# A change to a kernel

A Trainium2 kernel in raw Bass. Each change is traced through the code before it is run; then its result is given, and at the end why.

## The inputs

From the reference program:

~~~python
kernel_name = 'mk_conv_attn_hybrid_d2_conv_nchw256_r2_5ba38e'
~~~

The reference program's inputs, by name, type and shape:

~~~text
x: float32 [2, 128, 32, 32]
L0_conv_wq: float32 [128, 128]
L0_conv_bq: float32 [128]
L0_conv_wk: float32 [128, 128]
L0_conv_bk: float32 [128]
L0_conv_wv: float32 [128, 128]
L0_conv_bv: float32 [128]
L0_conv_gamma: float32 [128]
L0_conv_beta: float32 [128]
L1_attn_Wqkv: float32 [128, 3072]
L1_attn_bqkv: float32 [3072]
L1_attn_W0: float32 [1024, 128]
L1_attn_b0: float32 [128]
L1_ffn_Wr: float32 [128, 8]
L1_ffn_br: float32 [8]
L1_ffn_W1: float32 [8, 128, 256]
L1_ffn_b1: float32 [8, 256]
L1_ffn_W2: float32 [8, 256, 128]
L1_ffn_b2: float32 [8, 128]
L1_ffn_gamma: float32 [128]
L1_ffn_beta: float32 [128]
~~~

## The kernel

This version passes the check below. Parts that the changes do not touch are left out, as marked.

~~~python
from contextlib import ExitStack
import concourse.bass as bass
# ... lines 3 to 8 stand in the diff
AX_X = mybir.AxisListType.X
P = 128
NEG = -1.0e30
BIG = 3.0e38
def build(nc, t):
    x_in, out = t["x"], t["out"]
    B, C, H, W = x_in.shape
    HW = H * W
    N = B * HW
    assert C == P and W == 32 and B == 2
    GN_SIZE = C // 32
    UNROLL = 4
    CONV_ITERS = N // P // UNROLL
    CHUNKS = HW // P
    D = C
    HEADS = t["L1_attn_Wqkv"].shape[1] // (3 * D)
    GROUP_AT = [0]
    for r in range(3):
        GROUP_AT.append(GROUP_AT[-1] + (HW - r + 2) // 3)
    SCORE_SCALE = float(D) ** -0.5
    TILES = HW // P
# ... lines 30 to 34 left out
    def segments(section, image):
        first_row = (2 * section + image) * HW
        pieces = []
        for r in range(3):
            lo, hi = GROUP_AT[r], GROUP_AT[r + 1]
            cuts = [lo] + [c for c in (512,) if lo < c < hi] + [hi]
            for a, b in zip(cuts, cuts[1:]):
                pieces.append((a, b - a, (first_row + r) % 3, (first_row + r) // 3 + a - lo))
        return pieces
    def groups(section, image):
        first_row = (2 * section + image) * HW
        return [(GROUP_AT[r], GROUP_AT[r + 1], (first_row + r) % 3, (first_row + r) // 3) for r in range(3)]
    ctx = ExitStack()
    with ctx:
        def sb(name, shape, dt=F32):
            return ctx.enter_context(nc.sbuf_tensor(name, shape, dt))
        def sem(name):
            return ctx.enter_context(nc.semaphore(name))
        ps = ctx.enter_context(nc.psum_tensor("ps", [P, 8 * 512], F32))
        def bank(n, lo=0, hi=512, rows=P):
            return ps[0:rows, n * 512 + lo:n * 512 + hi]
        def slot(n, lo=0, hi=1024):
            return ps[:, n * 1024 + lo:n * 1024 + hi]
        ident = sb("ident", [P, P])
        ident_b = sb("ident_b", [P, P], BF16)
# ... lines 60 to 62 left out
        head_sel = sb("head_sel", [3 * HEADS, HEADS, P], BF16)
        x = sb("x", [P, N])
        conv_w = sb("conv_w", [P, 3, C])
        conv_wT = sb("conv_wT", [P, 3, C])
# ... lines 67 to 70 left out
        VEC = {n: cols[:, i:i + 1] for i, n in enumerate(
# ... lines 72 to 75 left out
        wqkv = sb("wqkv", [P, 3, D, HEADS])
        bqkv = sb("bqkv", [P, 3, HEADS])
        bqkv_q = sb("bqkv_q", [P, 3, HEADS])
        w0 = sb("w0", [P, HEADS, D])
        w1 = sb("w1", [P, E, FF])
        w2 = sb("w2", [P, E, FC, D])
        wr = sb("wr", [P, E])
        br = sb("br", [1, E])
        xg = sb("xg", [P, N])
        keys = sb("keys", [P, N])
        centred, squares = xg, keys
        vtok = sb("vtok", [P, 2, CHUNKS, C])
        conv_o = sb("conv_o", [P, N])
        x1 = sb("x1", [P, N])
        xn = sb("xn", [P, N])
        diagonals = sb("diagonals", [P, N])
        sd = sb("sd", [P, N // P])
# ... lines 93 to 113 stand in the diff
        diag_all = sb("diag_all", [P, HEADS * 2 * TILES])
        nmax_all = sb("nmax_all", [P, HEADS * 2 * TILES])
        sum_all = sb("sum_all", [P, HEADS * 2 * TILES])
# ... lines 117 to 119 left out
        aT = sb("aT", [3 * HEADS, 2, HW], BF16)
        vb = sb("vb", [P, 3, HEADS])
        vb_rest = sb("vb_rest", [P, 3, HEADS])
        vb3 = sb("vb3", [P, 3, 3, 3, HEADS], BF16)
# ... lines 124 to 130 stand in the diff
        mb = sb("mb", [P, 2])
# ... lines 132 to 141 left out
        mask_in = sem("mask_landed")
        conv_w_in, rows_in, wqkv_in, w0_in, ffn_in = (sem(n) for n in (
            "conv_w_landed", "rows_landed", "wqkv_landed", "w0_landed", "ffn_landed"))
        out_sem = sem("out_stored")
        consts, ident_made = sem("consts"), sem("ident_made")
        pool_step, dve_step, act_step = sem("pool_step"), sem("dve_step"), sem("act_step")
        gn_stats, gn_mean, gn_q, gn_var, gn_aff = (sem(n) for n in (
            "gn_stats", "gn_mean", "gn_q", "gn_var", "gn_aff"))
# ... lines 150 to 162 stand in the diff
            "fold_staged", "fold_T_ps", "fold_T_sb", "fold_m_ps", "fold_m_sb"))
        vb_ps, vb_sb, vbT_ps, vbT_sb = (sem(n) for n in ("vb_ps", "vb_sb", "vbT_ps", "vbT_sb"))
        def ln_sems(k):
# ... lines 166 to 173 stand in the diff
        v_staged = [sem(f"v_staged{p}") for p in range(2)]
        v_used = [sem(f"v_used{p}") for p in range(2)]
        ab_ps = [sem(f"ab_ps{b}") for b in range(2)]
        xs_sb = [sem(f"xs_sb{b}") for b in range(2)]
        xs_used = [sem(f"xs_used{b}") for b in range(2)]
        t1_ready, t1_beta = sem("t1_ready"), sem("t1_beta")
        mb_ready, lg_ps, r_in, r_exp = (sem(n) for n in ("mb_ready", "logits_ps", "r_in", "r_exp"))
# ... lines 181 to 186 stand in the diff
            second = [("score", 1, n) for n in range(TILES)]
            if not last:
                second[3:3] = [("next keys", 0, 0), ("next queries", 0, 0)]
            return jobs + second
        PRE = 2
        PER_HEAD = 2 * TILES + 4
        SLOTS = 4
        block = ctx.enter_context(nc.Block())
        @block.sync
        def _(sp):
# ... lines 197 to 203 stand in the diff
                         t["L1_attn_bqkv"].rearrange("(j d h) -> d j h", j=3, h=HEADS)).then_inc(wqkv_in, 16)
            sp.dma_start(w1[:, :, :], t["L1_ffn_W1"].rearrange("e c f -> c e f")).then_inc(ffn_in, 16)
            sp.dma_start(w2[:, :, :, :],
                         t["L1_ffn_W2"].rearrange("e (g f) c -> f e g c", f=P)).then_inc(ffn_in, 16)
            sp.dma_start(wr[:, :], t["L1_ffn_Wr"]).then_inc(ffn_in, 16)
            sp.dma_start(br[:, :], t["L1_ffn_br"].rearrange("(a e) -> a e", a=1)).then_inc(ffn_in, 16)
            of = out.rearrange("b c h w -> c b (h w)")
            for n in range(4):
                sp.wait_ge(out_ready, n + 1)
                b, half = n // 2, n % 2
# ... lines 214 to 217 left out
        def _(pool):
            g = nc.gpsimd
            count = [0]
            def step(inst):
                inst.then_inc(pool_step, 1)
                count[0] += 1
                pool.wait_ge(pool_step, count[0])
# ... lines 225 to 239 left out
            for part in range(3):
                inst = g.affine_select(out=head_sel[:, :, :], in_=head_sel[:, :, :], compare_op=ALU.not_equal,
                                       fill=1.0, base=-part * HEADS, pattern=[[-1, HEADS], [0, P]],
                                       channel_multiplier=1)
                if part < 2:
                    step(inst)
# ... lines 246 to 258 stand in the diff
                    g.tensor_copy(xv[:, b, lo:hi], xn[:, tok:tok + hi - lo]).then_inc(xv_ready, 1)
            def head(h, last):
# ... lines 261 to 284 stand in the diff
                    e = pool.value_load(top_i[0:1, b, k:k + 1], min_val=0, max_val=E - 1)
                    g.tensor_copy(w1s[:, b, k, :], w1[:, bass.ds(e, 1), :].rearrange("p o f -> p (o f)"))\
                        .then_inc(w1_ready, 1)
        @block.scalar
        def _(act):
# ... lines 290 to 305 left out
            a.activation(xg[:, HW:N], x[:, HW:N], ACT.Identity,
                         scale=st[:, 18:19], bias=st[:, 20:21]).then_inc(xg_ready[1], 1)
            act.wait_ge(cols_sb, 1)
            for n in range(4):
# ... lines 310 to 341 stand in the diff
            for n in range(4):
                a.activation(conv_o[:, n * 512:(n + 1) * 512], conv_o[:, n * 512:(n + 1) * 512], ACT.Relu,
                             scale=st[:, 30:31], bias=st[:, 31:32]).then_inc(bn_relu, 1)
# ... lines 345 to 351 left out
                a.activation(sd[:, :], sd[:, :], ACT.Sqrt).then_inc(LN[k]["sqrt"], 1)
# ... lines 353 to 389 stand in the diff
                act.wait_ge(aT_ps, b + 1)
                a.copy(aT[:, b, :], bank(6 + b, rows=3 * HEADS).bitcast(BF16)[:, 0:HW]).then_inc(aT_sb, 1)
# ... lines 392 to 394 left out
            a.activation(x1[:, :], t1[:, :], ACT.Identity, bias=VEC["L1_ffn_beta"]).then_inc(t1_beta, 1)
# ... lines 396 to 402 left out
            for n in range(8):
                b, half, k = n // 4, n // 2 % 2, n % 2
# ... lines 405 to 417 left out
        def _(pe):
# ... lines 419 to 438 left out
            for n in range(2 * CHUNKS):
                last = mm(bank(n // 4, (n % 4) * P, (n % 4 + 1) * P), xg[:, n * P:(n + 1) * P],
                          conv_wT[:, 2, :], start=True, stop=True)
                if n % 4 == 3:
                    last.then_inc(v_ps, 1)
# ... lines 444 to 495 stand in the diff
            pe.wait_ge(vb_sb, 1)
            vbank = bank(7, rows=3 * HEADS).bitcast(BF16)
            for q in range(3):
                for half, js in ((0, (0, 1, 2)),):
                    for j in js:
                        n = 3 * q + j
                        tgt = (vbank if n < 8 else bank(6, rows=3 * HEADS).bitcast(BF16))
# ... lines 503 to 522 left out
            variances(0, 4)
# ... lines 524 to 561 stand in the diff
                    last = nc.tensor.transpose(tgt[:, n * P:(n + 1) * P],
                                               a3[:, b * TILES + n, :, :].rearrange("p a h -> p (a h)"), ident_b[:, :])
                last.then_inc(aT_ps, 1)
            pe.wait_ge(aT_sb, 2)
            for b in range(2):
                opened = set()
                for at, n, j, _ in segments(2, b):
                    for q in range(3):
                        first = at // 512 not in opened
                        opened.add(at // 512)
# ... lines 572 to 594 stand in the diff
            variances(1, 0)
# ... lines 596 to 604 left out
            def hidden(n):
                b, half, k = n // 4, n // 2 % 2, n % 2
# ... lines 607 to 635 left out
        def _(dve):
            v = nc.vector
            count = [0]
            def step(inst):
                inst.then_inc(dve_step, 1)
                count[0] += 1
                dve.wait_ge(dve_step, count[0])
# ... lines 643 to 668 left out
            v.tensor_scalar(xg[:, 0:HW], x[:, 0:HW], st[:, 17:18], st[:, 19:20],
                            ALU.mult, ALU.add).then_inc(xg_ready[0], 1)
            vflat = vtok[:, :, :, :].rearrange("p b n c -> p (b n c)")
# ... lines 672 to 702 stand in the diff
            dve.wait_ge(dve_step, count[0])
            step(v.bn_aggr(st[:, 24:26], bn6[:, :, :]))
            v.tensor_scalar(st[:, 26:27], st[:, 25:26], 1e-5, None, ALU.add).then_inc(bn_eps, 1)
# ... lines 706 to 716 left out
            for part in range(3):
                src = vb if part != 1 else vb_rest
# ... lines 719 to 744 left out
            def scale(k, var_bank, spread_bank, out_to):
# ... lines 746 to 749 left out
                for i in range(N // P):
                    inst = v.tensor_scalar(diagonals[:, i * P:(i + 1) * P], ident[:, :], sd[:, i:i + 1], None,
                                           ALU.mult)
                    if i % 4 == 3:
                        inst.then_inc(LN[k]["diag"], 1)
                for c in range(4):
                    dve.wait_ge(LN[k]["spread"], c + 1)
                    v.tensor_tensor(out_to[:, c * 512:(c + 1) * 512], centred[:, c * 512:(c + 1) * 512],
                                    bank(spread_bank + c), ALU.mult).then_inc(LN[k]["out"], 1)
# ... lines 759 to 790 stand in the diff
# ... lines 791 to 797 left out
# ... lines 798 to 809 stand in the diff
                    lo, hi = GROUP_AT[r], GROUP_AT[r + 1]
                    v.scalar_tensor_tensor(t1[:, b * HW + r:(b + 1) * HW:3], slot(b, lo, hi), VEC["L1_attn_b0"],
# ... lines 812 to 897 left out
def kernel(**inputs):
# ... lines 899 to 904 left out
    for name in _INS:
        a = np.ascontiguousarray(inputs[name])
        arrays[f"in_{name}"] = a
        tensors[name] = nc.dram_tensor(f"in_{name}", a.shape, mybir.dt.from_np(a.dtype), kind="ExternalInput").ap()
    tensors["out"] = nc.dram_tensor("out_0", inputs["x"].shape, F32, kind="ExternalOutput").ap()
    _, _, h, w = inputs["x"].shape
    pair = np.arange(h * w * 49)
    row = pair // 49 // w + pair % 49 // 7 - 3
    col = pair // 49 % w + pair % 49 % 7 - 3
# ... lines 914 to 917 left out
    tensors["neighbours"] = nc.dram_tensor("neighbours", mask.shape, BF16, kind="ExternalInput").ap()
# ... lines 919 to 921 left out
~~~

## The check

Each version is built for the chip and then run in the instruction-level simulator with its race detector on. The run must end, and the outputs must be finite and agree with the reference within bounds. A version can fail by a data race, a semaphore race, a deadlock, NaN or inf, wrong values, a read of memory that it has not written, or a refusal by the build. The simulator fills memory that was never written with NaN and refuses most reads of bytes that still belong to an earlier tile.

## Change 1, to the kernel above

~~~diff
--- before.py
+++ after.py
@@ -3,6 +3,7 @@
 from concourse import mybir
 F32 = mybir.dt.float32
 BF16 = mybir.dt.bfloat16
+F32R = mybir.dt.float32r
 U32 = mybir.dt.uint32
 ALU = mybir.AluOpType
 ACT = mybir.ActivationFunctionType
@@ -93,21 +94,23 @@
         st = sb("st", [P, 64])
         bn6 = sb("bn6", [P, 4, 6])
         conv_q = sb("conv_q", [P, UNROLL, P])
-        scratch = sb("scratch", [P, 2, UNROLL * HW])
-        probs, probsT = (scratch[:, i, :].rearrange("p (u k) -> p u k", u=UNROLL) for i in range(2))
-        late = scratch[:, :, :].rearrange("p a k -> p (a k)")
+        with ExitStack() as early:
+            probs = early.enter_context(nc.sbuf_tensor("probs", [P, UNROLL, HW], F32))
+            probsT = early.enter_context(nc.sbuf_tensor("probsT", [P, UNROLL, HW], F32))
+        with ExitStack() as middle:
+            kT_hi, kT_lo, qT_hi, qT_lo = (
+                middle.enter_context(nc.sbuf_tensor(n, [P, 2, HW], F32R)) for n in ("kT_hi", "kT_lo", "qT_hi", "qT_lo"))
+        late_buf = sb("late", [P, 4 * N])
+        late = late_buf[:, :]
         negmax = sb("negmax", [P, UNROLL])
         maxima = sb("maxima", [P, UNROLL])
         psums = sb("psums", [P, UNROLL])
         precip = sb("precip", [P, UNROLL])
         otok = sb("otok", [P, UNROLL, C])
-        w_head = sb("w_head", [P, 3, D])
+        w_head = sb("w_head", [P, 2, 3, D])
         w_headT = sb("w_headT", [P, 3, D])
         fold = sb("fold", [P, HEADS, 3, D])
-        kq = sb("kq", [P, 2, 2, HW])
-        kT, qT = kq[:, 0, :, :], kq[:, 1, :, :]
-        neighbours = kq[:, :, :, :].rearrange("p a b n -> p (a b n)").bitcast(BF16)\
-            .rearrange("p (i k) -> p i k", k=HW)
+        neighbours = sb("neighbours_sb", [P, TILES, HW], BF16)
         exps = sb("exps", [P, 2, HW], BF16)
         diag_junk = sb("diag_junk", [P, P])
         diag8 = sb("diag8", [P, 2, TILES])
@@ -124,7 +127,7 @@
         vbT = sb("vbT", [3 * HEADS, 3, 3, P], BF16)
         xv = sb("xv", [P, 2, HW])
         xs = late[:, 3 * N:4 * N].rearrange("p (b n) -> p b n", b=2)
-        fold_h = sb("fold_h", [P, 2, 3, D])
+        fold_h = w_head
         sel_h = sb("sel_h", [3 * HEADS, 2, P], BF16)
         xs_flat = xs[:, :, :].rearrange("p b n -> p (b n)")
         t1 = late[:, 0:N]
@@ -150,13 +153,10 @@
         xg_ready = [sem(f"xg_ready{b}") for b in range(2)]
         wT_ps, wT_sb, cols_ps, cols_sb = (sem(n) for n in ("wT_ps", "wT_sb", "cols_ps", "cols_sb"))
         k_ps, k_sb, v_ps, v_sb = (sem(n) for n in ("k_ps", "k_sb", "v_ps", "v_sb"))
-        def per_tile(name):
-            return [sem(f"{name}{u}") for u in range(UNROLL)]
         cq_ps, cq_sb, cs_ps, cg_sb, cm_sb, ce_sb, ct_ps, ct_sb, co_ps, co_sb, cx_ps, cr_sb = (
             sem(n) for n in ("cq_ps", "cq_sb", "cs_ps", "cg_sb", "cm_sb", "ce_sb",
                              "ct_ps", "ct_sb", "co_ps", "co_sb", "cx_ps", "cr_sb"))
-        cx_sb = per_tile("cx_sb")
-        cmax_sb = sem("cmax_sb")
+        cx_sb, cmax_sb = sem("cx_sb"), sem("cmax_sb")
         gn_eps, gn_root, bn_eps, bn_root = (sem(n) for n in ("gn_eps", "gn_root", "bn_eps", "bn_root"))
         bn_aff, bn_relu, x1_ready = sem("bn_aff"), sem("bn_relu"), sem("x1_ready")
         f_stage, f_T_ps, f_T_sb, f_m_ps, f_m_sb = (sem(n) for n in (
@@ -166,8 +166,9 @@
             return {n: sem(f"ln{k}_{n}") for n in (
                 "mean", "centred", "square", "var", "eps", "sqrt", "diag", "spread", "out")}
         LN = [ln_sems(k) for k in range(3)]
-        staged, job_ps, job_done, tile_maxed, diag_full, diag_saved = (sem(n) for n in (
-            "w_head_staged", "job_ps", "job_done", "tile_maxed", "diag_full", "diag_saved"))
+        hi_ready, split_done = sem("hi_ready"), sem("split_done")
+        staged, job_ps, exp_done, tile_maxed, diag_full, diag_saved = (sem(n) for n in (
+            "w_head_staged", "job_ps", "exp_done", "tile_maxed", "diag_full", "diag_saved"))
         bq_ready = sem("bq_ready")
         a_exp, a_sum, a3_ready, aT_ps, aT_sb = (sem(n) for n in ("a_exp", "a_sum", "a3_ready", "aT_ps", "aT_sb"))
         xv_ready = sem("xv_ready")
@@ -181,6 +182,27 @@
         idx_ready, w1_ready, w2_ready = sem("idx_ready"), sem("w1_ready"), sem("w2_ready")
         h_ps, h_sb, y_ps, u_ready = (sem(n) for n in ("h_ps", "h_sb", "y_ps", "u_ready"))
         out_ready = sem("out_ready")
+        def conv_tile(it, u, lag):
+            v = (u - lag) % UNROLL
+            start = (u - lag) // UNROLL * UNROLL
+            if isinstance(it, int):
+                n = it * UNROLL + start + v
+                return (n, v) if 0 <= n < N // P else None
+            return it * UNROLL + (start + v), v
+        def conv_row(it, u, lag):
+            return it * (UNROLL // 2) + ((u - lag) // UNROLL * (UNROLL // 2) + (u - lag) % UNROLL // 2)
+        def at_row(it, u, lag, size):
+            row = conv_row(it, u, lag)
+            return slice(row * size, (row + 1) * size) if isinstance(it, int) else bass.ds(row * size, size)
+        def in_loop(eng, first, end, body, *tail):
+            for i in range(first):
+                body(i)
+            with eng.Fori(first, end) as i:
+                body(i)
+            for i in tail:
+                body(i)
+        def at_head(h):
+            return slice(h, h + 1) if isinstance(h, int) else bass.ds(h, 1)
         def head_jobs(last):
             jobs = [("score", 0, n) for n in range(TILES)]
             jobs[3:3] = [("keys", 1, 0), ("queries", 1, 0)]
@@ -197,7 +219,7 @@
             xf = x_in.rearrange("b c h w -> c b (h w)")
             for b in range(2):
                 sp.dma_start(x[:, b * HW:(b + 1) * HW], xf[:, b, :]).then_inc(x_in_sem[b], 16)
-            sp.dma_start(neighbours, t["neighbours"].rearrange("(i p) k -> p i k", p=P)).then_inc(mask_in, 16)
+            sp.dma_start(neighbours[:, :, :], t["neighbours"].rearrange("(i p) k -> p i k", p=P)).then_inc(mask_in, 16)
             sp.dma_start(wqkv[:, :, :, :],
                          t["L1_attn_Wqkv"].rearrange("c (j d h) -> c j d h", j=3, h=HEADS)).then_inc(wqkv_in, 16)
             sp.dma_start(bqkv[:, :, :],
@@ -246,13 +268,22 @@
                 else:
                     inst.then_inc(consts, 1)
             pool.wait_ge(wqkv_in, 32)
-            with pool.Fori(0, HEADS) as h:
-                pool.wait_ge(f_T_ps, h)
-                g.tensor_copy(w_head[:, :, :], wqkv[:, :, :, bass.ds(h, 1)].rearrange("p j d o -> p j (d o)"))\
+            def stage_fold(h):
+                if not (isinstance(h, int) and h == 0):
+                    pool.wait_ge(f_T_ps, h)
+                g.tensor_copy(w_head[:, 0, :, :], wqkv[:, :, :, at_head(h)].rearrange("p j d o -> p j (d o)"))\
                     .then_inc(f_stage, 1)
+            in_loop(pool, 1, HEADS, stage_fold)
             g.tensor_scalar(bqkv_q[:, :, :], bqkv[:, :, :], SCORE_SCALE, None, ALU.mult).then_inc(bq_ready, 1)
             pool.wait_ge(f_T_ps, HEADS)
-            g.tensor_copy(w_head[:, :, :], wqkv[:, :, :, 0]).then_inc(staged, 1)
+            def stage(h):
+                src = wqkv[:, :, :, at_head(h)].rearrange("p j d o -> p j (d o)")
+                g.tensor_copy(w_head[:, 0, :, :], src).then_inc(staged, 1)
+                pool.wait_ge(bq_ready, 1)
+                pool.wait_ge(staged, h * 2 + 1)
+                g.tensor_scalar(w_head[:, 1, :, :], w_head[:, 0, :, :], SCORE_SCALE, None, ALU.mult)\
+                    .then_inc(staged, 1)
+            stage(0)
             pool.wait_ge(LN[0]["out"], 4)
             for b in range(2):
                 for lo, hi, _, tok in groups(2, b):
@@ -261,24 +292,24 @@
                 for b in range(2):
                     if b == 0 and not last:
                         pool.wait_ge(job_ps, PRE + h * PER_HEAD + 5)
-                        g.tensor_copy(w_head[:, :, :], wqkv[:, :, :, bass.ds(h + 1, 1)]
-                                      .rearrange("p j d o -> p j (d o)")).then_inc(staged, 1)
+                        stage(h + 1)
                     pool.wait_ge(diag_full, h * 2 + b + 1)
                     if last:
                         dst = diag_all[:, (2 * h + b) * TILES:(2 * h + b + 1) * TILES]
                     else:
                         dst = diag_all[:, bass.ds(h * (2 * TILES) + b * TILES, TILES)]
                     g.tensor_copy(dst, diag8[:, b, :]).then_inc(diag_saved, 1)
-            with pool.Fori(0, HEADS - 1) as h:
-                head(h, False)
-            head(HEADS - 1, True)
-            with pool.Fori(0, HEADS // 2) as h2:
+            in_loop(pool, 1, HEADS - 1, lambda h: head(h, isinstance(h, int) and h == HEADS - 1), HEADS - 1)
+            def stage_values(h2):
                 for p in range(2):
-                    pool.wait_ge(v_used[p], h2)
-                    g.tensor_copy(fold_h[:, p, :, :], fold[:, bass.ds(h2 * 2 + p, 1), :, :]
+                    if not (isinstance(h2, int) and h2 == 0):
+                        pool.wait_ge(v_used[p], h2)
+                    pair = h2 * 2 + p
+                    g.tensor_copy(sel_h[:, p, :], head_sel[:, at_head(pair), :].rearrange("p o m -> p (o m)"))\
+                        .then_inc(v_staged[p], 1)
+                    g.tensor_copy(fold_h[:, p, :, :], fold[:, at_head(pair), :, :]
                                   .rearrange("p o j d -> p (o j) d")).then_inc(v_staged[p], 1)
-                    g.tensor_copy(sel_h[:, p, :], head_sel[:, bass.ds(h2 * 2 + p, 1), :]
-                                  .rearrange("p o m -> p (o m)")).then_inc(v_staged[p], 1)
+            in_loop(pool, 1, HEADS // 2, stage_values)
             pool.wait_ge(idx_ready, 2)
             for b in range(2):
                 for k in range(TOPK):
@@ -310,32 +341,38 @@
                 act.wait_ge(k_ps, n + 1)
                 a.activation(keys[:, n * 512:(n + 1) * 512], bank(4 + n), ACT.Identity,
                              bias=VEC["L0_conv_bk"]).then_inc(k_sb, 1)
-            with act.Fori(0, CONV_ITERS) as it:
+            def conv_step(it):
                 for u in range(UNROLL):
-                    act.wait_ge(cq_ps, it * UNROLL + (u + 1))
-                    a.activation(conv_q[:, u, :], slot(u, 0, P), ACT.Identity,
-                                 bias=VEC["L0_conv_bq"]).then_inc(cq_sb, 1)
-                for u in range(UNROLL):
-                    act.wait_ge(cm_sb, it * UNROLL + (u + 1))
-                    act.wait_ge(cr_sb, it * UNROLL)
-                    a.activation(probs[:, u, :], probs[:, u, :], ACT.Exp, bias=negmax[:, u:u + 1],
-                                 accum_out=psums[:, u:u + 1]).then_inc(ce_sb, 1)
-                for u in range(UNROLL):
-                    act.wait_ge(ct_ps, it * UNROLL + (u + 1))
-                    act.wait_ge(co_ps, it * UNROLL)
-                    a.copy(probsT[:, u, :], slot(u)).then_inc(ct_sb, 1)
-                for u in range(UNROLL):
-                    act.wait_ge(cx_ps, it * UNROLL + (u + 1))
-                    at = (u // 2) * HW + (u % 2) * P
-                    a.activation(conv_o[:, bass.ds(it * (2 * P) + at, P)], slot(u, 0, P), ACT.Identity,
-                                 bias=VEC["L0_conv_bv"]).then_inc(cx_sb[u], 1)
-            with act.Fori(0, HEADS) as h:
+                    exponentiate(it, u)
+                    if conv_tile(it, u, 4):
+                        n, v = conv_tile(it, u, 4)
+                        act.wait_ge(cx_ps, n + 1)
+                        a.activation(conv_o2[:, v % 2, at_row(it, u, 4, P)], slot(v, 0, P), ACT.Identity,
+                                     bias=VEC["L0_conv_bv"]).then_inc(cx_sb, 1)
+                    if conv_tile(it, u, 2):
+                        n, v = conv_tile(it, u, 2)
+                        act.wait_ge(ct_ps, n + 1)
+                        a.copy(probsT[:, v, :], slot(v)).then_inc(ct_sb, 1)
+                    if conv_tile(it, u, 0):
+                        n, v = conv_tile(it, u, 0)
+                        act.wait_ge(cq_ps, n + 1)
+                        a.activation(conv_q[:, v, :], slot(v, 0, P), ACT.Identity,
+                                     bias=VEC["L0_conv_bq"]).then_inc(cq_sb, 1)
+            def exponentiate(it, u):
+                if conv_tile(it, u, 2):
+                    n, v = conv_tile(it, u, 2)
+                    act.wait_ge(cm_sb, n + 1)
+                    a.activation(probs[:, v, :], probs[:, v, :], ACT.Exp, bias=negmax[:, v:v + 1],
+                                 accum_out=psums[:, v:v + 1]).then_inc(ce_sb, 1)
+            conv_o2 = conv_o[:, :].rearrange("p (b n) -> p b n", b=2)
+            in_loop(act, 1, CONV_ITERS, conv_step, CONV_ITERS)
+            def fold_head(h):
                 act.wait_ge(f_T_ps, h + 1)
-                act.wait_ge(f_m_ps, h)
                 a.copy(w_headT[:, :, :], bank(4, 0, 3 * D).rearrange("p (j d) -> p j d", j=3)).then_inc(f_T_sb, 1)
                 act.wait_ge(f_m_ps, h + 1)
-                a.copy(fold[:, bass.ds(h, 1), :, :].rearrange("p o j d -> p (o j) d"),
+                a.copy(fold[:, at_head(h), :, :].rearrange("p o j d -> p (o j) d"),
                        bank(5, 0, 3 * D).rearrange("p (j d) -> p j d", j=3)).then_inc(f_m_sb, 1)
+            in_loop(act, 1, HEADS, fold_head)
             act.wait_ge(bn_eps, 1)
             a.activation(st[:, 26:27], st[:, 26:27], ACT.Sqrt).then_inc(bn_root, 1)
             act.wait_ge(bn_aff, 1)
@@ -353,37 +390,33 @@
             squares_of(0)
             root(0)
             act.wait_ge(bq_ready, 1)
-            def project(kind, b, h, static):
+            def evacuate(kind, b, h, s):
                 section = 1 if "keys" in kind else 0
-                dst, bias, scale = (kT, bqkv, 1.0) if section else (qT, bqkv_q, SCORE_SCALE)
-                return section, dst, bias, scale
-            def evacuate(kind, b, h, s):
-                section, dst, bias, scale = project(kind, b, h, isinstance(h, int))
-                for i, (lo, hi, j, _) in enumerate(groups(section, b)):
-                    bb = bias[:, j, h:h + 1] if isinstance(h, int) else bias[:, j, bass.ds(h, 1)]
-                    inst = a.activation(dst[:, b, lo:hi], slot(s, lo, hi), ACT.Identity, scale=scale, bias=bb)
-                inst.then_inc(job_done, 1)
+                dst, bias = (kT_hi, bqkv) if section else (qT_hi, bqkv_q)
+                for lo, hi, j, _ in groups(section, b):
+                    a.activation(dst[:, b, lo:hi], slot(s, lo, hi), ACT.Identity, bias=bias[:, j, at_head(h)])\
+                        .then_inc(hi_ready, 1)
             for g, kind in enumerate(("keys", "queries")):
                 act.wait_ge(job_ps, g + 1)
                 evacuate(kind, 0, 0, g)
-            def head(h, last):
+            def head(h):
+                last = isinstance(h, int) and h == HEADS - 1
                 scores = 0
                 for n, (kind, b, tile) in enumerate(head_jobs(last)):
                     s = (PRE + n) % SLOTS
                     if kind == "score":
                         col = h * (2 * TILES) + scores
-                        at = slice(col, col + 1) if isinstance(h, int) else bass.ds(col, 1)
+                        at = at_head(col)
                         scores += 1
                         act.wait_ge(tile_maxed, h * (4 * TILES) + 2 * scores)
-                        act.wait_ge(job_done, h * PER_HEAD + PRE + n - 1)
-                        a.activation(exps[:, n % 2, :], slot(s), ACT.Exp, bias=nmax_all[:, at],
-                                     accum_out=sum_all[:, at]).then_inc(job_done, 1)
+                        if not (isinstance(h, int) and h == 0 and scores <= 2):
+                            act.wait_ge(exp_done, h * (2 * TILES) + scores - 2)
+                        a.activation(exps[:, scores % 2, :], slot(s), ACT.Exp, bias=nmax_all[:, at],
+                                     accum_out=sum_all[:, at]).then_inc(exp_done, 1)
                     else:
                         act.wait_ge(job_ps, PRE + h * PER_HEAD + n + 1)
                         evacuate(kind, b, h + 1 if "next" in kind else h, s)
-            with act.Fori(0, HEADS - 1) as h:
-                head(h, False)
-            head(HEADS - 1, True)
+            in_loop(act, 1, HEADS - 1, head, HEADS - 1)
             act.wait_ge(a_sum, 1)
             a.activation(a_all[:, :], a_rest[:, :], ACT.Exp).then_inc(a_exp, 1)
             for b in range(2):
@@ -444,52 +477,61 @@
             pe.wait_ge(k_sb, 4)
             pe.wait_ge(v_sb, 4)
             pe.wait_ge(mask_in, 16)
-            with pe.Fori(0, CONV_ITERS) as it:
+            def conv_step(it):
                 for u in range(UNROLL):
-                    pe.wait_ge(cx_sb[u], it)
-                    at = (u // 2) * HW + (u % 2) * P
-                    mm(slot(u, 0, P), conv_wT[:, 0, :], xg[:, bass.ds(it * (2 * P) + at, P)],
-                       start=True, stop=True).then_inc(cq_ps, 1)
-                for u in range(UNROLL):
-                    pe.wait_ge(cq_sb, it * UNROLL + (u + 1))
-                    for half in range(2):
-                        lo, hi = half * 512, (half + 1) * 512
-                        mm(slot(u, lo, hi), conv_q[:, u, :], keys[:, (u // 2) * HW + lo:(u // 2) * HW + hi],
-                           start=True, stop=False)
-                        last = mm(slot(u, lo, hi), ident_b[:, :],
-                                  neighbours[:, bass.ds(it * 2 + u % 2, 1), lo:hi].rearrange("p o k -> p (o k)"),
-                                  start=False, stop=True)
-                    last.then_inc(cs_ps, 1)
-                for u in range(UNROLL):
-                    pe.wait_ge(ce_sb, it * UNROLL + (u + 1))
-                    for k in range(CHUNKS):
-                        last = nc.tensor.transpose(slot(u, k * P, (k + 1) * P), probs[:, u, k * P:(k + 1) * P],
-                                                   ident[:, :])
-                    last.then_inc(ct_ps, 1)
-                for u in range(UNROLL):
-                    pe.wait_ge(ct_sb, it * UNROLL + (u + 1))
-                    for k in range(CHUNKS):
-                        last = mm(slot(u, 0, P), probsT[:, u, k * P:(k + 1) * P], vtok[:, u // 2, k, :],
-                                  start=(k == 0), stop=(k == CHUNKS - 1))
-                    last.then_inc(co_ps, 1)
-                for u in range(UNROLL):
-                    pe.wait_ge(co_sb, it * UNROLL + (u + 1))
-                    nc.tensor.transpose(slot(u, 0, P), otok[:, u, :], ident[:, :]).then_inc(cx_ps, 1)
-            for u in range(UNROLL):
-                pe.wait_ge(cx_sb[u], CONV_ITERS)
+                    if conv_tile(it, u, 1):
+                        n, v = conv_tile(it, u, 1)
+                        pe.wait_ge(cq_sb, n + 1)
+                        row = at_head(conv_row(it, u, 1))
+                        for half in range(2):
+                            lo, hi = half * 512, (half + 1) * 512
+                            mm(slot(v, lo, hi), conv_q[:, v, :], keys[:, (v % 2) * HW + lo:(v % 2) * HW + hi],
+                               start=True, stop=False)
+                            last = mm(slot(v, lo, hi), ident_b[:, :],
+                                      neighbours[:, row, lo:hi].rearrange("p o k -> p (o k)"),
+                                      start=False, stop=True)
+                        last.then_inc(cs_ps, 1)
+                    if conv_tile(it, u, 4):
+                        n, v = conv_tile(it, u, 4)
+                        pe.wait_ge(co_sb, n + 1)
+                        nc.tensor.transpose(slot(v, 0, P), otok[:, v, :], ident[:, :]).then_inc(cx_ps, 1)
+                    if conv_tile(it, u, 2):
+                        n, v = conv_tile(it, u, 2)
+                        pe.wait_ge(ce_sb, n + 1)
+                        for k in range(CHUNKS):
+                            last = nc.tensor.transpose(slot(v, k * P, (k + 1) * P), probs[:, v, k * P:(k + 1) * P],
+                                                       ident[:, :])
+                        last.then_inc(ct_ps, 1)
+                    if conv_tile(it, u, 0):
+                        n, v = conv_tile(it, u, 0)
+                        if conv_tile(it, u, 4):
+                            pe.wait_ge(cx_sb, conv_tile(it, u, 4)[0] + 1)
+                        mm(slot(v, 0, P), conv_wT[:, 0, :], xg2[:, v % 2, at_row(it, u, 0, P)],
+                           start=True, stop=True).then_inc(cq_ps, 1)
+                    if conv_tile(it, u, 3):
+                        n, v = conv_tile(it, u, 3)
+                        pe.wait_ge(ct_sb, n + 1)
+                        for k in range(CHUNKS):
+                            last = mm(slot(v, 0, P), probsT[:, v, k * P:(k + 1) * P], vtok[:, v % 2, k, :],
+                                      start=(k == 0), stop=(k == CHUNKS - 1))
+                        last.then_inc(co_ps, 1)
+            xg2 = xg[:, :].rearrange("p (b n) -> p b n", b=2)
+            in_loop(pe, 1, CONV_ITERS, conv_step, CONV_ITERS)
+            pe.wait_ge(cx_sb, N // P)
             pe.wait_ge(w0_in, 16)
-            with pe.Fori(0, HEADS) as h:
+            def fold_head(h):
                 pe.wait_ge(f_stage, h + 1)
-                pe.wait_ge(f_T_sb, h)
                 for j in range(3):
-                    last = nc.tensor.transpose(bank(4, j * D, (j + 1) * D), w_head[:, j, :], ident[:, :])
+                    last = nc.tensor.transpose(bank(4, j * D, (j + 1) * D), w_head[:, 0, j, :], ident[:, :])
                 last.then_inc(f_T_ps, 1)
                 pe.wait_ge(f_T_sb, h + 1)
-                pe.wait_ge(f_m_sb, h)
+                if not (isinstance(h, int) and h == 0):
+                    pe.wait_ge(f_m_sb, h)
                 for j in range(3):
                     last = mm(bank(5, j * D, (j + 1) * D), w_headT[:, j, :],
-                              w0[:, bass.ds(h, 1), :].rearrange("p o c -> p (o c)"), start=True, stop=True)
+                              w0[:, at_head(h), :].rearrange("p o c -> p (o c)"), start=True, stop=True)
                 last.then_inc(f_m_ps, 1)
+            in_loop(pe, 1, HEADS, fold_head)
             for h in range(HEADS):
                 last = mm(bank(6, 3 * h, 3 * h + 3), w0[:, h, :], bqkv[:, :, h], start=True, stop=True)
             last.then_inc(vb_ps, 1)
@@ -524,38 +566,45 @@
             spread(0, 0)
             pe.wait_ge(vbT_sb, 2)
             pe.wait_ge(LN[0]["out"], 4)
-            pe.wait_ge(staged, 1)
+            pe.wait_ge(staged, 2)
             def project(kind, b, s):
                 section = 1 if "keys" in kind else 0
                 for at, n, j, tok in segments(section, b):
-                    last = mm(slot(s, at, at + n), w_head[:, j, :], xn[:, tok:tok + n], start=True, stop=True)
+                    last = mm(slot(s, at, at + n), w_head[:, 1 - section, j, :], xn[:, tok:tok + n], start=True, stop=True)
                 last.then_inc(job_ps, 1)
             project("keys", 0, 0)
             project("queries", 0, 1)
-            def head(h, last_head):
+            def head(h):
+                zeroth, last_head = (isinstance(h, int) and h == k for k in (0, HEADS - 1))
+                scores = 0
+                order = head_jobs(False)
                 for n, (kind, b, tile) in enumerate(head_jobs(last_head)):
                     g = PRE + n
-                    if isinstance(h, int) or g >= SLOTS:
-                        pe.wait_ge(job_done, h * PER_HEAD + g - SLOTS + 1)
-                    else:
-                        pe.wait_ge(job_done, h * PER_HEAD)
+                    before = n - SLOTS
+                    if order[before][0] == "score" and not (zeroth and before < 0):
+                        pe.wait_ge(exp_done, h * (2 * TILES) + sum(o[0] == "score" for o in order[:before + 1])
+                                   if before >= 0 else
+                                   h * (2 * TILES) - sum(o[0] == "score" for o in order[before:]) + 1)
+                    elif before >= 0:
+                        pe.wait_ge(split_done, h * 4 + PRE + sum(o[0] != "score" for o in order[:before + 1]))
                     if kind == "score":
                         if tile == 0:
-                            pe.wait_ge(job_done, h * PER_HEAD + (PRE if b == 0 else PRE + 5))
+                            pe.wait_ge(split_done, h * 4 + PRE + 2 * b)
+                        rows_ = slice(tile * P, (tile + 1) * P)
                         for half in range(2):
-                            last = mm(slot(g % SLOTS, half * 512, (half + 1) * 512),
-                                      kT[:, b, tile * P:(tile + 1) * P], qT[:, b, half * 512:(half + 1) * 512],
-                                      start=True, stop=True)
+                            cols_ = slice(half * 512, (half + 1) * 512)
+                            tgt = slot(g % SLOTS, half * 512, (half + 1) * 512)
+                            mm(tgt, kT_hi[:, b, rows_], qT_hi[:, b, cols_], start=True, stop=False)
+                            mm(tgt, kT_hi[:, b, rows_], qT_lo[:, b, cols_], start=False, stop=False)
+                            last = mm(tgt, kT_lo[:, b, rows_], qT_hi[:, b, cols_], start=False, stop=True)
                         last.then_inc(job_ps, 1)
                     else:
                         if kind == "next keys":
-                            pe.wait_ge(staged, h + 2)
+                            pe.wait_ge(staged, h * 2 + 4)
                         project(kind, b, g % SLOTS)
-            with pe.Fori(0, HEADS - 1) as h:
-                head(h, False)
-            head(HEADS - 1, True)
+            in_loop(pe, 1, HEADS - 1, head, HEADS - 1)
             pe.wait_ge(a3_ready, 3)
-            pe.wait_ge(job_done, PRE + HEADS * PER_HEAD - 2)
+            pe.wait_ge(exp_done, HEADS * 2 * TILES)
             for b in range(2):
                 tgt = bank(6 + b, rows=3 * HEADS).bitcast(BF16)
                 for n in range(TILES):
@@ -572,23 +621,33 @@
                         mm(slot(b, at, at + n), vbT[:, j, q, :], aT[:, b, at:at + n], start=first, stop=False,
                            skip_group_check=True)
             pe.wait_ge(xv_ready, 6)
-            with pe.Fori(0, HEADS // 2) as h2:
+            def broadcast(h, p, b):
+                if not (isinstance(h, int) and h == 0):
+                    pe.wait_ge(xs_sb[b], h)
+                for half in range(2):
+                    last = mm(slot(2 + b, half * 512, (half + 1) * 512), sel_h[:, p, :],
+                              aT[:, b, half * 512:(half + 1) * 512], start=True, stop=True)
+                last.then_inc(ab_ps[b], 1)
+            def value_products(h, p, b):
+                pe.wait_ge(xs_sb[b], h + 1)
+                for at, n, j, _ in segments(2, b):
+                    last = mm(slot(b, at, at + n), fold_h[:, p, j, :], xs[:, b, at:at + n],
+                              start=False, stop=False, skip_group_check=True)
+                last.then_inc(xs_used[b], 1)
+            def values(h2):
                 for p in range(2):
-                    pe.wait_ge(v_staged[p], 2 * h2 + 2)
-                    for b in range(2):
-                        pe.wait_ge(xs_sb[b], 2 * h2 + p)
-                        for half in range(2):
-                            last = mm(slot(2 + b, half * 512, (half + 1) * 512), sel_h[:, p, :],
-                                      aT[:, b, half * 512:(half + 1) * 512], start=True, stop=True)
-                        last.then_inc(ab_ps[b], 1)
-                    for b in range(2):
-                        pe.wait_ge(xs_sb[b], 2 * h2 + p + 1)
-                        for at, n, j, _ in segments(2, b):
-                            last = mm(slot(b, at, at + n), fold_h[:, p, j, :], xs[:, b, at:at + n],
-                                      start=False, stop=False, skip_group_check=True)
-                        last.then_inc(xs_used[b], 1)
-                    last = mm(bank(4, 0, 2), ident[:, :], ident[:, 0:2], start=True, stop=True)
-                    last.then_inc(v_used[p], 1)
+                    h = h2 * 2 + p
+                    pe.wait_ge(v_staged[p], h2 * 2 + 2)
+                    broadcast(h, p, 0)
+                    if not (isinstance(h, int) and h == 0):
+                        value_products(h - 1, 1 - p, 1)
+                        v_free(1 - p)
+                    broadcast(h, p, 1)
+                    value_products(h, p, 0)
+            def v_free(p):
+                mm(bank(4, 0, 2), ident[:, :], ident[:, 0:2], start=True, stop=True).then_inc(v_used[p], 1)
+            in_loop(pe, 1, HEADS // 2, values)
+            value_products(HEADS - 1, 1, 1)
             for c in range(4):
                 pe.wait_ge(t1_ready, 3 if c < 2 else 6)
                 channel_means(1, c, t1, "mean", 4 + c)
@@ -672,31 +731,31 @@
             for n in range(4):
                 dve.wait_ge(v_ps, n + 1)
                 v.tensor_copy(vflat[:, n * 512:(n + 1) * 512], bank(n)).then_inc(v_sb, 1)
-            with dve.Fori(0, CONV_ITERS) as it:
+            def conv_step(it):
                 for u in range(UNROLL):
-                    dve.wait_ge(cs_ps, it * UNROLL + (u + 1))
-                    dve.wait_ge(ct_ps, it * UNROLL)
-                    v.tensor_scalar(probs[:, u, :], slot(u), 0.0, NEG, ALU.is_equal, ALU.mult)\
-                        .then_inc(cg_sb, 1)
-                    dve.wait_ge(v_sb, 4)
-                    dve.wait_ge(ce_sb, it * UNROLL)
-                    dve.wait_ge(cg_sb, it * UNROLL + (u + 1))
-                    v.tensor_tensor_reduce(out=probs[:, u, :], in0=slot(u), in1=probs[:, u, :],
-                                           scale=1.0, scalar=-BIG, op0=ALU.add, op1=ALU.max,
-                                           accum_out=maxima[:, u:u + 1]).then_inc(cmax_sb, 1)
-                    dve.wait_ge(cmax_sb, it * UNROLL + (u + 1))
-                    v.tensor_scalar(negmax[:, u:u + 1], maxima[:, u:u + 1], -1.0, None, ALU.mult)\
-                        .then_inc(cm_sb, 1)
-                for u in range(UNROLL):
-                    dve.wait_ge(ce_sb, it * UNROLL + (u + 1))
-                    v.reciprocal(precip[:, u:u + 1], psums[:, u:u + 1]).then_inc(cr_sb, 1)
-                for u in range(UNROLL):
-                    dve.wait_ge(co_ps, it * UNROLL + (u + 1))
-                    dve.wait_ge(cr_sb, it * UNROLL + (u + 1))
-                    v.tensor_scalar(otok[:, u, :], slot(u, 0, P), precip[:, u:u + 1], None, ALU.mult)\
-                        .then_inc(co_sb, 1)
-            for u in range(UNROLL):
-                dve.wait_ge(cx_sb[u], CONV_ITERS)
+                    if conv_tile(it, u, 1):
+                        n, w = conv_tile(it, u, 1)
+                        dve.wait_ge(cs_ps, n + 1)
+                        v.tensor_scalar(probs[:, w, :], slot(w), 0.0, NEG, ALU.is_equal, ALU.mult)\
+                            .then_inc(cg_sb, 1)
+                        dve.wait_ge(v_sb, 4)
+                        dve.wait_ge(cg_sb, n + 1)
+                        v.tensor_tensor_reduce(out=probs[:, w, :], in0=slot(w), in1=probs[:, w, :],
+                                               scale=1.0, scalar=-BIG, op0=ALU.add, op1=ALU.max,
+                                               accum_out=maxima[:, w:w + 1]).then_inc(cmax_sb, 1)
+                        dve.wait_ge(cmax_sb, n + 1)
+                        v.tensor_scalar(negmax[:, w:w + 1], maxima[:, w:w + 1], -1.0, None, ALU.mult)\
+                            .then_inc(cm_sb, 1)
+                    if conv_tile(it, u, 3):
+                        n, w = conv_tile(it, u, 3)
+                        dve.wait_ge(ce_sb, n + 1)
+                        v.reciprocal(precip[:, w:w + 1], psums[:, w:w + 1]).then_inc(cr_sb, 1)
+                        dve.wait_ge(co_ps, n + 1)
+                        dve.wait_ge(cr_sb, n + 1)
+                        v.tensor_scalar(otok[:, w, :], slot(w, 0, P), precip[:, w:w + 1], None, ALU.mult)\
+                            .then_inc(co_sb, 1)
+            in_loop(dve, 1, CONV_ITERS, conv_step, CONV_ITERS)
+            dve.wait_ge(cx_sb, N // P)
             for n in range(4):
                 v.bn_stats(bn6[:, n, :], conv_o[:, n * 512:(n + 1) * 512]).then_inc(dve_step, 1)
             count[0] += 4
@@ -759,32 +818,49 @@
             for c in range(4):
                 centre(0, c, x1, c)
             scale(0, 4, 0, xn)
-            def head(h, last):
-                scores = 0
-                for n, (kind, b, tile) in enumerate(head_jobs(last)):
-                    if kind != "score":
-                        continue
+            def remainder(kind, b, h, s, count_):
+                section = 1 if "keys" in kind else 0
+                hi_, lo_, bias = (kT_hi, kT_lo, bqkv) if section else (qT_hi, qT_lo, bqkv_q)
+                for i, (lo, hi, j, _) in enumerate(groups(section, b)):
+                    dve.wait_ge(hi_ready, count_ * 3 + (i + 1))
+                    inst = v.scalar_tensor_tensor(lo_[:, b, lo:hi], slot(s, lo, hi), bias[:, j, at_head(h)],
+                                                  hi_[:, b, lo:hi].bitcast(F32), ALU.add, ALU.subtract)
+                inst.then_inc(split_done, 1)
+            for g, kind in enumerate(("keys", "queries")):
+                remainder(kind, 0, 0, g, g)
+            def head(h):
+                zeroth, last = (isinstance(h, int) and h == k for k in (0, HEADS - 1))
+                jobs = head_jobs(last)
+                order = [n for n in range(len(jobs)) if jobs[n][0] == "score"]
+                done_after = {2: 3, 5: 4, 12: 13, 15: 14}
+                scores = projected = 0
+                for n in order:
+                    kind, b, tile = jobs[n]
                     s = (PRE + n) % SLOTS
                     col = h * (2 * TILES) + scores
-                    at = slice(col, col + 1) if isinstance(h, int) else bass.ds(col, 1)
                     scores += 1
                     dve.wait_ge(job_ps, PRE + h * PER_HEAD + n + 1)
-                    v.tensor_reduce(nmax_all[:, at], slot(s), AX_X, ALU.max, negate=True).then_inc(tile_maxed, 1)
-                    if tile == 0:
+                    v.tensor_reduce(nmax_all[:, at_head(col)], slot(s), AX_X, ALU.max, negate=True)\
+                        .then_inc(tile_maxed, 1)
+                    if tile == 0 and not zeroth:
                         dve.wait_ge(diag_saved, h * 2)
-                    dve.wait_ge(tile_maxed, h * (4 * TILES) + 2 * scores - 2)
+                    if not (zeroth and n == 0):
+                        dve.wait_ge(tile_maxed, h * (4 * TILES) + 2 * scores - 2)
                     v.tensor_tensor_reduce(out=diag_junk[:, :], in0=slot(s, tile * P, (tile + 1) * P),
                                            in1=ident[:, :], scale=1.0, scalar=0.0, op0=ALU.mult, op1=ALU.add,
                                            accum_out=diag8[:, b, tile:tile + 1]).then_inc(tile_maxed, 1)
                     if tile == TILES - 1:
                         dve.wait_ge(tile_maxed, h * (4 * TILES) + 2 * scores)
                         v.tensor_copy(st[:, 42:43], st[:, 30:31]).then_inc(diag_full, 1)
-            with dve.Fori(0, HEADS - 1) as h:
-                head(h, False)
-            head(HEADS - 1, True)
+                    if n in done_after and done_after[n] < len(jobs) and jobs[done_after[n]][0] != "score":
+                        m = done_after[n]
+                        remainder(jobs[m][0], jobs[m][1], h + 1 if "next" in jobs[m][0] else h,
+                                  (PRE + m) % SLOTS, h * 4 + PRE + projected)
+                        projected += 1
+            in_loop(dve, 1, HEADS - 1, head, HEADS - 1)
             dve.wait_ge(diag_saved, 2 * HEADS)
             v.tensor_tensor(a_rest[:, :], diag_all[:, :], nmax_all[:, :], ALU.add).then_inc(a_sum, 1)
-            dve.wait_ge(job_done, PRE + HEADS * PER_HEAD - 2)
+            dve.wait_ge(exp_done, HEADS * 2 * TILES)
             step(v.reciprocal(sum_all[:, :], sum_all[:, :]))
             dve.wait_ge(a_exp, 1)
             step(v.tensor_tensor(a_all[:, :], a_all[:, :], sum_all[:, :], ALU.mult))
@@ -798,12 +874,13 @@
             step(v.tensor_tensor(by_tile(a_all), by_tile(a_rest), a3[:, :, 1, :], ALU.subtract))
             v.tensor_copy(a3[:, :, 2, :], by_tile(a_all)).then_inc(a3_ready, 1)
             dve.wait_ge(xv_ready, 6)
-            with dve.Fori(0, HEADS // 2) as h2:
-                for p in range(2):
-                    for b in range(2):
-                        dve.wait_ge(ab_ps[b], 2 * h2 + p + 1)
-                        dve.wait_ge(xs_used[b], 2 * h2 + p)
-                        v.tensor_tensor(xs[:, b, :], xv[:, b, :], slot(2 + b), ALU.mult).then_inc(xs_sb[b], 1)
+            def scale_tokens(h):
+                for b in range(2):
+                    dve.wait_ge(ab_ps[b], h + 1)
+                    if not (isinstance(h, int) and h == 0):
+                        dve.wait_ge(xs_used[b], h)
+                    v.tensor_tensor(xs[:, b, :], xv[:, b, :], slot(2 + b), ALU.mult).then_inc(xs_sb[b], 1)
+            in_loop(dve, 1, HEADS, scale_tokens)
             for b in range(2):
                 dve.wait_ge(xs_used[b], HEADS)
                 for r in range(3):
~~~

### Trace

1. The hunks in order.
   - `F32R` is added.
   - `scratch` is replaced by three overlaid generations: `probs`/`probsT`, then `kT_hi`..`qT_lo`, then `late`. `w_head` gains a plane, `kq` goes, and `neighbours_sb` gets its own bytes.
   - `fold_h` becomes `w_head`.
   - `cx_sb` and `cmax_sb` become single semaphores. `job_done` is split into `exp_done`, `hi_ready` and `split_done`.
   - Helpers `conv_tile`, `conv_row`, `at_row`, `in_loop` and `at_head` are added.
   - The mask DMA targets the new tensor.
   - Pool: first trips peeled, a scaled `w_head` plane, `stage_values`.
   - ACT: a skewed conv pipeline, a peeled fold, and `evacuate` writing only the hi halves.
   - PE: the same skew, three-product scores, and values split into `broadcast`, `value_products` and `v_free`.
   - DVE: the skewed conv, `remainder`, and `scale_tokens`.

2. Space per partition. `probs` plus `probsT` is 32 KiB, the four F32R tensors are 32 KiB, and `late` is 32 KiB, replacing a 32 KiB `scratch`. `kq` (16 KiB) gives way to `neighbours_sb` (8 x 1024 x 2 = 16 KiB). `w_head` grows by 1.5 KiB and `fold_h` drops 3 KiB. The total shrinks.

3. Conv indices. `conv_tile` gives n = 4·it + u − lag and v = n mod 4, and `conv_row` gives n // 2. At it=0, u=0 only lag 0 exists. At it=1, u=0 the lags give tiles 4, 3, 2, 1, 0. At it=4 (`CONV_ITERS` = 2048/128/4), u=3, lag 4 gives tile 15 and lag 0 gives 19, which returns `None`. All sixteen tiles pass each stage once.

4. Could the skewed conv deadlock or reuse a slot early? At step s, PE scores s−1 need `cq_sb` from ACT step s−1. The transpose of s−4 needs `co_sb` from DVE step s−1. `ct_ps` of s−2 needs ACT's exp at the start of step s, fed by DVE step s−1. The query for tile s waits `pe.wait_ge(cx_sb, conv_tile(it, u, 4)[0] + 1)`, which ACT posts at step s after `cx_ps`. No cycle appears. `probs[v]` is rewritten by DVE only after `cs_ps` n+1, which follows PE's transposes of tile n−4; the Trainium skill's tensor engine page has matmuls start and finish in program order. `psums[v]` is protected because the `cr_sb` wait of tile n−4 precedes `cm_sb` of tile n on DVE.

5. Overlay ordering. `kT_hi` covers old `probs` bytes, but its first writer, ACT's `evacuate`, follows projections that come after the conv, fold and LN chain. `t1` takes those bytes after the last head, and `xs` takes those of `qT_lo`. `fold_h` is `w_head`: Pool's `stage_values` follows its wait on the last `diag_full`, which follows the last head's projections. This closes.

6. Head jobs. The job list has 20 entries: keys and queries at 3, 4, 13 and 14. Job 7 reuses the slot of job 3 and waits `split_done` ≥ 4h+3, which DVE posts after score 2. Job 8 waits 4h+4, posted after score 5, which PE has already issued. Job 10 has tile 0 with b=1 and waits 4h+4. Job 0 of a later head waits `exp_done` ≥ 16h−3, the end of the fourth-last score. The counts agree.

7. `evacuate` beside `remainder`. Groups are 0..342, 342..683 and 683..1024 of one slot. DVE starts group 0 after the first `hi_ready`, while ACT may be reading group 1; both read the lower bank. The PSUM page of the Trainium skill counts simultaneous reads by two engines on one bank and quadrant as a collision. Nothing in the printed code orders group 0 on DVE against group 1 on ACT. Whether the check's detector counts a pair of reads is not shown, so this remains a possible fault. The operands themselves are plain: one PSUM and one SBUF input, with a `[P,1]` bias.

8. The values loop on PE, for head h with p:
   - `pe.wait_ge(v_staged[p], h2 * 2 + 2)`
   - `broadcast(h, p, 0)` writes `slot(2, ...)`
   - for h > 0, `value_products(h - 1, 1 - p, 1)`, then `v_free(1 - p)`
   - `broadcast(h, p, 1)`, then `value_products(h, p, 0)`.

   `v_free` is `mm(bank(4, 0, 2), ident[:, :], ident[:, 0:2], start=True, stop=True)`. Do those columns belong to anyone? `bank(4)` starts at 4 x 512 = 2048, and `slot(2)` starts at 2 x 1024 = 2048. So `bank(4, 0, 2)` is columns 0 and 1 of `slot(2)`, the b=0 broadcast target.

9. Who reads them then? DVE's `scale_tokens(h)` waits `ab_ps[0]` ≥ h+1 and runs `v.tensor_tensor(xs[:, b, :], xv[:, b, :], slot(2 + b), ALU.mult)`, reading all 1024 columns of `slot(2)`. Take h=1:
   - PE waits `xs_sb[0]` ≥ 1, broadcasts into slot 2, and `ab_ps[0]` becomes 2.
   - DVE may now read slot 2, once `xs_used[0]` ≥ 1.
   - PE goes on to `value_products(0, 0, 1)`, which waits `xs_sb[1]` ≥ 1. That is head 0, image 1, a DVE result earlier than the read in question.
   - PE then issues `v_free(0)` into columns 0 and 1 of bank 4.

   The first PE wait that covers DVE's read of head 1, image 0 is `xs_sb[0]` ≥ 2, inside `value_products(1, 1, 0)`, after `v_free`. The read is ordered after the broadcast only, because `ab_ps[0]` was posted by the broadcast.

10. Was this closed before? In the removed block the dummy matmul followed both images' waits `pe.wait_ge(xs_sb[b], 2 * h2 + p + 1)`, so slot 2 had already been read for that head, and the next broadcast overwrote it. The move took that order away. It recurs for h = 1 to `HEADS - 1`: a PE write and a DVE read of the same bytes, unordered. If PE lands first, columns 0 and 1 of the broadcast hold identity entries and `xs` is wrong; if DVE is mid-read, bank 4 collides.

11. The remaining semaphores in that phase count evenly: `v_used[p]` is met h2 times before Pool's trip h2, and the final `value_products(HEADS - 1, 1, 1)` brings `xs_used[1]` to `HEADS`. No hang precedes the race.

12. Weighing. Conv, overlays and head counts close. The read pair in step 7 is possible and comes earlier; the write against read in steps 8 to 10 is unordered on every schedule. Both belong to the same class. Wrong values could follow from the second, but the race detector should report the unordered access first. The forecast is a data race, on `bank(4, 0, 2)` against DVE's read of `slot(2)` if the earlier reads are not flagged.

Verdict before the run: it fails with a data race (chance of passing: 4 in 100).

### Result

The version failed with a data race.

~~~text
PsumBankConflict: PSUM bank conflict (core 0): DVE READ(ps) and the earlier Activation READ(ps) both use PSUM bank 0, partitions 0-31, and nothing orders them: the earlier instruction is Activation instruction #114 and engine DVE is only synchronized with Activation instructions through #113.
Prior Instruction I-491 : ACT Activation out=[dt.float32r@kT_hi_set+342:[[2048, 128], [1, 341]]] in=[dt.float32@ps_set+342:[[4096, 128], [1, 341]], dt.float32@bqkv_set:[[24, 128], [1, 1]], 1, 0] func=ActivationFunctionType.Identity  update:S[hi_ready]++1
Current Instruction I-2374 : DVE TensorScalarPtr wait:S[hi_ready]>=1 out=[dt.float32r@kT_lo_set:[[2048, 128], [1, 342]]] in=[dt.float32@ps_set:[[4096, 128], [1, 342]], dt.float32@bqkv_set+16:[[24, 128], [1, 1]], dt.float32@kT_hi_set:[[2048, 128], [1, 342]]] op0=AluOpType.add reverse0=False op1=AluOpType.subtract reverse1=False apply_transpose=False is_tensor_scalar_addr=False is_scalar_tensor_tensor=True is_tensor_tensor_scan=False negate_second_output=False 
~~~

## Trying a fix

Step 7 found it: DVE's `hi_ready` >= 1 admits group 0 while Activation #114 reads bank 0 from column 342. DVE must await all three groups. Steps 8 to 10 cover `v_free`. Separately, PE's `order` gives the last head's job 17 `split_done` >= 4h+5; only 4h+4 arrives.

~~~diff
--- before.py
+++ after.py
@@ -578,5 +578,5 @@
                 zeroth, last_head = (isinstance(h, int) and h == k for k in (0, HEADS - 1))
                 scores = 0
-                order = head_jobs(False)
+                order = head_jobs(last_head)
                 for n, (kind, b, tile) in enumerate(head_jobs(last_head)):
                     g = PRE + n
@@ -642,7 +642,8 @@
                     if not (isinstance(h, int) and h == 0):
                         value_products(h - 1, 1 - p, 1)
-                        v_free(1 - p)
                     broadcast(h, p, 1)
                     value_products(h, p, 0)
+                    if not (isinstance(h, int) and h == 0):
+                        v_free(1 - p)
             def v_free(p):
                 mm(bank(4, 0, 2), ident[:, :], ident[:, 0:2], start=True, stop=True).then_inc(v_used[p], 1)
@@ -823,5 +824,5 @@
                 hi_, lo_, bias = (kT_hi, kT_lo, bqkv) if section else (qT_hi, qT_lo, bqkv_q)
                 for i, (lo, hi, j, _) in enumerate(groups(section, b)):
-                    dve.wait_ge(hi_ready, count_ * 3 + (i + 1))
+                    dve.wait_ge(hi_ready, count_ * 3 + 3)
                     inst = v.scalar_tensor_tensor(lo_[:, b, lo:hi], slot(s, lo, hi), bias[:, j, at_head(h)],
                                                   hi_[:, b, lo:hi].bitcast(F32), ALU.add, ALU.subtract)
~~~

Each remainder now starts after its whole evacuation. `v_free` follows the `xs_sb[0]` >= h+1 wait, so DVE has left `slot(2)`, and its counts stay the same. In the last head, job 17 waits `exp_done` >= 16h+12, its slot's previous score; the four jobs before any head are still scores. Pool stages values slightly later, without a cycle. The left-out users of `late` and numerical agreement remain the main risks, so passing is likely but not certain. Chance of passing: 82 in 100.

The patched version passed the check.

The pass confirms the patched version whole; it was not run on a chip. The wait cures the reported fault by adding the missing order. "DVE must await all three groups" is too strong for group 0: in bank 0 it needs two increments, so an overlap with ACT's bank 1 group is given up. "The four jobs before any head are still scores" fails for head 0, which follows keys and queries. The `order` and `v_free` hunks are not proven singly.

## Why change 1 failed

The deciding rule comes from the PSUM page of the Trainium skill: two engines may not access one bank and quadrant at once, reads against reads included, even at disjoint columns. Before change 1 ACT alone evacuated the projection slots, so no DVE read could meet it there.

A chip could give wrong results too, where the reads overlap in time: the same page measured `PSUM_COLLISION` on 20 of 20 executes and mostly wrong data for colliding readers.

The trace in hindsight. Step 7 found the reported pair; the message settles its doubt that read pairs count. Step 12 named `bank(4, 0, 2)` only for the case that the earlier reads are not flagged; they were flagged. Step 1 is wrong on one point: `cmax_sb` was already a single semaphore, and only `cx_sb` became one.

Step 6, "The counts agree", is false for the last head, which has 18 jobs, not 20. At n=17, before=13, `order[13]` from `head_jobs(False)` is "next keys", so PE waits `split_done` ≥ 28+2+3 = 33 (`HEADS` is 8: the message's 24-element `bqkv` row over 3). DVE posts 2+7·4+2 = 32, so PE would hang; no run showed it. Step 12's "head counts close" and step 11's "No hang precedes the race" (the values race) fall with it. The patched version takes `order` from `head_jobs(last_head)`.

Steps 8 to 10 recount correctly, though no run reported that race. The patched version issues `v_free` after the `xs_sb[0]` wait that covers DVE's read.

To carry over. When a change lets a second engine access a PSUM slot that another engine is evacuating in pieces, check that the wait covers every piece that shares a bank and a quadrant with that access, not just the columns being accessed. When a static last trip has a shorter job list, recount its waits with that list.
